# A change to a kernel

A Trainium2 kernel in raw Bass. Each change is traced through the code before it is run; then its result is given, and at the end why.

## The inputs

From the reference program:

~~~python
kernel_name = 'mk_xattn_seq_d4_seqx_r8_4ece1c'
~~~

The reference program's inputs, by name, type and shape:

~~~text
x: float32 [4, 256, 160]
ctx_768: float32 [4, 512, 96]
L0_xattn_Wq: float32 [160, 160]
L0_xattn_Wk: float32 [96, 160]
L0_xattn_Wv: float32 [96, 160]
L0_xattn_Wo: float32 [160, 160]
L0_xattn_bo: float32 [160]
L1_xattn_n1_g: float32 [160]
L1_xattn_n1_b: float32 [160]
L1_xattn_q1: float32 [160, 160]
L1_xattn_k1: float32 [160, 160]
L1_xattn_v1: float32 [160, 160]
L1_xattn_o1_w: float32 [160, 160]
L1_xattn_o1_b: float32 [160]
L1_xattn_n2_g: float32 [160]
L1_xattn_n2_b: float32 [160]
L1_xattn_q2: float32 [160, 160]
L1_xattn_k2: float32 [96, 160]
L1_xattn_v2: float32 [96, 160]
L1_xattn_o2_w: float32 [160, 160]
L1_xattn_o2_b: float32 [160]
L1_xattn_n3_g: float32 [160]
L1_xattn_n3_b: float32 [160]
L1_xattn_ff_w1: float32 [160, 1280]
L1_xattn_ff_b1: float32 [1280]
L1_xattn_ff_w2: float32 [640, 160]
L1_xattn_ff_b2: float32 [160]
L2_xattn_Wq: float32 [160, 160]
L2_xattn_Wk: float32 [96, 160]
L2_xattn_Wv: float32 [96, 160]
L2_xattn_Wq_ca: float32 [4, 160]
L2_xattn_Wk_ca: float32 [96, 160]
L2_xattn_Wv_ca: float32 [96, 160]
L2_xattn_Wout: float32 [160, 160]
L2_xattn_b_out: float32 [160]
L3_xattn_n1_g: float32 [160]
L3_xattn_n1_b: float32 [160]
L3_xattn_q1: float32 [160, 160]
L3_xattn_k1: float32 [160, 160]
L3_xattn_v1: float32 [160, 160]
L3_xattn_o1_w: float32 [160, 160]
L3_xattn_o1_b: float32 [160]
L3_xattn_n2_g: float32 [160]
L3_xattn_n2_b: float32 [160]
L3_xattn_q2: float32 [160, 160]
L3_xattn_k2: float32 [96, 160]
L3_xattn_v2: float32 [96, 160]
L3_xattn_o2_w: float32 [160, 160]
L3_xattn_o2_b: float32 [160]
L3_xattn_n3_g: float32 [160]
L3_xattn_n3_b: float32 [160]
L3_xattn_ff_w1: float32 [160, 1280]
L3_xattn_ff_b1: float32 [1280]
L3_xattn_ff_w2: float32 [640, 160]
L3_xattn_ff_b2: float32 [160]
~~~

## The kernel

This version passes the check below. Parts that the changes do not touch are left out, as marked.

~~~python
from contextlib import ExitStack
import numpy as np
import concourse.bass as bass
from concourse import mybir
F32 = mybir.dt.float32
FR = mybir.dt.float32r
ALU = mybir.AluOpType
ACT = mybir.ActivationFunctionType
AX = mybir.AxisListType
B, SQ, D = 4, 256, 160
SK, C = 512, 96
P = 128
TQ = SQ // P
D2 = D - P
FF = 4 * D
FC = FF // P
NCA = 4
# ... lines 18 to 20 left out
ATT = {
    0: dict(kind="cross", H=20, dh=8, sr=32, nq=SQ, nk=SK, hps=2, hpm=1),
    1: dict(kind="self", H=20, dh=8, sr=32, nq=SQ, nk=SQ, hps=2, hpm=2),
    2: dict(kind="cross", H=20, dh=8, sr=32, nq=SQ, nk=SK, hps=2, hpm=1),
    3: dict(kind="enc", H=8, dh=20, sr=64, nq=SQ, nk=NENC, hps=2, hpm=1),
    4: dict(kind="ca", H=8, dh=20, sr=64, nq=C, nk=SQ, hps=4, hpm=2),
    5: dict(kind="self", H=20, dh=8, sr=32, nq=SQ, nk=SQ, hps=2, hpm=2),
# ... lines 28 to 39 stand in the diff
W_MAIN = {"q0": (0, 160), "o0": (160, 320), "q3": (320, 480), "o3": (480, 640)}
W_BLOCK = {"qkv": (0, 480), "o1": (480, 640), "q2": (640, 800), "o2": (800, 960), "w1": (960, 2240)}
W_CTX = {0: (0, 320), 3: (320, 640), "ca": (640, 960)}
BIAS = {0: 0, 1: 1, 2: 2, "ff1": 3, 3: 4, 5: 5, 6: 6, "ff3": 7}
LNS = {1: 0, 2: 1, "ff1": 2, 5: 3, 6: 4, "ff3": 5}
def chunk_rows(nk, c):
    return min(P, nk - P * c)
def q_tiles(u):
    return [(t, P) for t in range(TQ)] if ATT[u]["nq"] == SQ else [(TQ, ATT[u]["nq"])]
# ... lines 49 to 56 left out
def background(ph, b):
    def ctx_keys(u):
        s = []
        for pair in range(2):
            s += [("kv_proj", u, b, t) for t in (2 * pair, 2 * pair + 1)]
            s += [("k_tr", u, b, pair, gg) for gg in range(3 if ATT[u]["sr"] == 32 else 2)]
        return s
    def queries(u):
        n = 3 if ATT[u]["sr"] == 32 else 2
        return [("m_zero", u, b), ("q_proj", u, b)] + [("q_tr", u, b, gg) for gg in range(n)]
    def own_keys(u):
        return ([("m_zero", u, b)] + [("qkv_proj", u, b, t) for t in range(TQ)] + [("k_tr", u, b, 0, gg) for gg in range(3)]
                + [("q_tr", u, b, gg) for gg in range(3)])
# ... lines 70 to 91 stand in the diff
    keys, rest = background(-1, b + 2)[0]
    return [last + [keys], [rest]]
def plan():
    quads, slots, span = [], [], {}
    for r in range(PAIRS):
        for ph, us in enumerate(PHASES):
            for b in (2 * r, 2 * r + 1):
                first = len(slots)
                for u in us:
                    a = ATT[u]
                    n_c = -(-a["nk"] // P)
                    for qd in range(a["H"] // 4):
# ... lines 104 to 108 left out
                        quads.append(dict(n=n, b=b, u=u, qd=qd, start=start, n_c=n_c, first=start == first,
                                          slots=list(range(start, len(slots))),
                                          items=[(t, rows, list(range(h, h + a["hpm"])))
                                                 for h in range(4 * qd, 4 * qd + 4, a["hpm"]) for t, rows in q_tiles(u)]))
                span[ph, b] = (first, len(slots))
    due = {}
    def put(s, rank, step):
        due[step] = (s, rank, len(due))
# ... lines 117 to 142 left out
    stages = []
    for lo, hi, parts, after in windows:
        hi -= M_LEAD + FIRST_W + K_LEAD + 1
        steps = [s for lists in parts for s in spread_lists(lists)]
        for i, s in enumerate(steps):
            put(lo + (i * max(hi - lo, 1)) // len(steps), 4, s)
        stages += [(after, lists) for lists in parts]
    for s in range(total):
# ... lines 151 to 185 stand in the diff
                if slots[s]["c"] == c:
                    pv_of[s] = ("pv", q["n"], c)
    def needs(step):
# ... lines 189 to 195 stand in the diff
        if kind == "negm":
            return [("max", step[1], len(quads[step[1]]["items"]) - 1)]
        if kind == "mtr":
            return [("negm", step[1])]
# ... lines 200 to 202 left out
        if kind == "pv":
            return ([("st", max(s for s in quads[step[1]]["slots"] if slots[s]["c"] == step[2]))]
                    + ([("oev", step[1] - 1)] if step[1] and step[2] == 0 else []))
        if kind == "oev":
            return [("pv", step[1], quads[step[1]]["n_c"] - 1)]
        if kind == "kv_proj":
# ... lines 209 to 218 stand in the diff
            return [("o_nat", step[1], step[2], i) for i in range(1 if step[1] == 3 else 3)]
        if kind == "o_proj":
# ... lines 221 to 229 stand in the diff
            return [("ff_g", *step[1:], i) for i in range(3)]
        if kind == "ff_o":
            return [("ff_a", *step[1:], i) for i in range(3)]
# ... lines 233 to 250 stand in the diff
            need = needs(step)
# ... lines 252 to 281 stand in the diff
    print("PLAN", clock)
# ... lines 283 to 293 stand in the diff
def parts_of(u, i):
    if u == 4:
        return [(qd, 0, C) for qd in range(2)]
    if u == 3:
        return [(qd, t, P) for t in range(TQ) for qd in range(2)]
    return [(qd, i, P) for qd in range(4)] if i < 2 else [(4, t, P) for t in range(TQ)]
def build(nc, io):
    order, quads, slots = plan()
    value, seen, turn, uses = {}, {}, {}, 0
    for step in order:
        kinds = {step[0]}
        if step[0] == "pv" and step[2] == -(-ATT[quads[step[1]]["u"]]["nk"] // P) - 1:
            kinds.add("pv_last")
        for name, by in SIGNALS.items():
            if kinds & by:
# ... lines 309 to 315 stand in the diff
    with ExitStack() as ctx:
        def sb(name, shape, dt=F32):
            return ctx.enter_context(nc.sbuf_tensor(name, shape, dt))
        def sem(name):
            return ctx.enter_context(nc.semaphore(name))
# ... lines 321 to 327 stand in the diff
        wb2 = sb("wb2", [D2, 2240])
        wbc = sb("wbc", [C, 320])
        wc = sb("wc", [C, 960])
# ... lines 331 to 341 left out
        def two(name, shape, dt=F32):
# ... lines 343 to 356 left out
        qs20 = two("qs20", [P, TQ, 20, 32], FR)
        qs8 = two("qs8", [P, TQ + 1, 8, 64], FR)
# ... lines 359 to 363 left out
        kbd = two("kbd", [P, 32])
        kbd2 = two("kbd2", [D2, 32])
        vbd = two("vbd", [32, D])
# ... lines 367 to 373 stand in the diff
        mv = sb("mv", [P, TQ, 2])
        rstd = sb("rstd", [P, TQ])
        rinv = sb("rinv", [P, 4, 20])
        cT = sb("cT", [P, C])
        cT2 = sb("cT2", [D2, C])
        cq = sb("cq", [P, C])
        cq2 = sb("cq2", [D2, C])
        cs = sb("cs", [C, 32])
# ... lines 382 to 389 stand in the diff
        s_blk = [sem(f"block_weights{i}") for i in range(2 * PAIRS)]
        s_used = sem("probs_used")
        dve_link = sem("dve_link")
        act_link = sem("act_link")
        pool_link = sem("pool_link")
        s_out = sem("stored")
        s_w = sem("weights_in")
        s_setup = sem("setup_done")
        def of(u):
            return P // ATT[u]["sr"]
        def region(u, h):
# ... lines 401 to 409 stand in the diff
                for s in quads[step[1]]["slots"]:
                    if slots[s]["c"] == step[2]:
                        if slots[s]["last"]:
# ... lines 413 to 422 left out
        def taken(eng, step):
            b, k = turn[step]
            eng.wait_ge(spare_taken[b], k + 1)
        def query_stack(u, b):
            return qs20[b] if ATT[u]["sr"] == 32 else qs8[b]
# ... lines 428 to 432 left out
        with nc.Block() as block:
            @block.sync
            def _(sp):
                for dst, src in ((ident, "ident"), (wc, "w_ctx"), (wm, "w_main"), (wm2, "w_main2"), (cols, "cols"),
                                 (cols2, "cols2"), (wqca, "w_qca"), (spread, "spread"), (kmask, "kmask"),
                                 (kmask2, "kmask2"), (vmask, "vmask")):
                    sp.dma_start(dst[:, :], io[src]).then_inc(s_w, 16)
                sp.dma_start(bias[:, :], io["bias"].broadcast_to([P, 8 * D])).then_inc(s_w, 16)
                sp.wait_ge(s_w, 12 * 16)
            @block.scalar
            def _(act):
                act.wait_ge(s_w, 12 * 16)
                nc.scalar.activation(identr[:, :], ident[:, :], ACT.Copy).then_inc(s_setup, 1)
# ... lines 446 to 452 stand in the diff
                nc.vector.memset(v8[0][:, :, :, 20:21], 1.0)
                nc.vector.memset(v8[1][:, :, :, 20:21], 1.0).then_inc(s_setup, 1)
            @block.gpsimd
            def _(pool):
# ... lines 457 to 462 left out
        with nc.Block() as block:
            @block.sync
            def _(sp):
                def block_weights(k):
                    for dst, src in ((wb, "w_blk"), (wb2, "w_blk2"), (wbc, "w_blkc")):
                        sp.dma_start(dst[:, :], io[src][k % 2]).then_inc(s_blk[k], 16)
                def context_in(b):
                    sp.dma_start(ctx_n[b][:, :, :], io["ctx"][b].rearrange("(t r) c -> r t c", r=P)).then_inc(s_in[b], 16)
                def last_rows_in(b):
                    sp.dma_start(ca_n[b][:, :], io["ctx"][b][NENC:SK, :]).then_inc(s_ca[b], 16)
                for b in range(B):
                    if b < 2:
                        context_in(b)
                    sp.dma_start(x[b][:, :, :], io["x"][b].rearrange("(t r) d -> r t d", r=P)).then_inc(s_in[b], 16)
# ... lines 477 to 479 left out
                for step in order:
                    if step[0] == "kdma":
                        n = step[1]
                        u, b, qd = quads[n]["u"], quads[n]["b"], quads[n]["qd"]
                        a = ATT[u]
# ... lines 485 to 494 stand in the diff
                            sp.dma_start(ring[rows, n % RING, region(u, h), 0:a["nk"]].bitcast(F32),
                                         dense_keys(u, b, g)[rows, 0:a["nk"]]).then_inc(ring_in[n % RING], 16)
# ... lines 497 to 505 stand in the diff
                    elif step[0] == "store":
# ... lines 507 to 512 stand in the diff
                def take(step):
                    b, k = turn[step]
                    if k:
                        pe.wait_ge(spare_taken[b], k)
# ... lines 517 to 520 left out
                for step in order:
                    kind = step[0]
                    if kind == "st":
# ... lines 524 to 529 left out
                        if s >= N_ST:
                            pe.wait_ge(S["probs_ready"], slot_value("probs_ready", s - N_ST))
                        kr = chunk_rows(a["nk"], c)
# ... lines 533 to 536 left out
                        mm.then_inc(S["scores_full"], 1)
                    elif kind == "max":
                        _, n, i = step
                        u, b = quads[n]["u"], quads[n]["b"]
                        a = ATT[u]
                        t, rows, heads = quads[n]["items"][i]
                        if i == 0:
                            last = [s for s in order if s[0] == "q_tr" and s[1] == u and s[2] == b][-1]
                            taken(pe, last)
                            pe.wait_ge(ring_in[n % RING], 16 * ring_dmas[n])
                        o = value["max_full", step] - 1
                        if o >= N_MX:
                            pe.wait_ge(S["max_taken"], o - N_MX + 1)
                        tt = 0 if t == TQ else t
                        for j, h in enumerate(heads):
                            mm = pe.matmul(mx_ps[o % N_MX][0:rows, j * a["nk"]:(j + 1) * a["nk"]],
# ... lines 553 to 555 left out
                    elif kind == "mtr":
# ... lines 557 to 560 left out
                        pe.wait_ge(S["negm_ready"], value["negm_ready", ("negm", n)])
# ... lines 562 to 568 left out
                    elif kind == "pv":
                        _, n, c = step
# ... lines 571 to 576 left out
                        if c == 0 and qd == 0:
                            last = [s for s in order if s[0] in ("kv_proj", "qkv_proj", "x_keys") and
                                    (s[1:3] == (u, b) if s[0] != "x_keys" else (u == 4 and s[1] == b))][-1]
                            pe.wait_ge(S["k_high"], value["k_high", last])
                        kr = chunk_rows(a["nk"], c)
# ... lines 582 to 587 left out
                                               start=(c == 0), stop=(c == -(-a["nk"] // P) - 1), tile_position=(0, 32 * j))
# ... lines 589 to 599 left out
                    elif kind == "kv_proj":
                        _, u, b, t = step
# ... lines 602 to 606 left out
                        kr = chunk_rows(ATT[u]["nk"], t)
                        w = wbc[:, :] if u in (2, 6) else wc[:, W_CTX[u][0]:W_CTX[u][1]]
                        pe.matmul(bank[0:kr, 0:320], ctxT[b][:, t * P:t * P + kr], w, start=True, stop=True).then_inc(full, 1)
                    elif kind == "k_tr":
                        _, u, b, pr, gg = step
                        bank, full = take(step)
                        if u == 4:
                            pe.wait_ge(S["x_split"], value["x_split", ("x_keys", b)])
# ... lines 615 to 620 left out
                        ks = ks20 if ATT[u]["sr"] == 32 else ks8
                        ng = ATT[u]["H"] // of(u)
                        for k, g in enumerate(range(2 * gg, min(2 * gg + 2, ng))):
                            for t in range(2):
                                kr = chunk_rows(ATT[u]["nk"], 2 * pr + t)
# ... lines 626 to 628 left out
                        mm.then_inc(full, 1)
                    elif kind == "h_tr":
                        _, tag, b = step
# ... lines 632 to 638 stand in the diff
                            pe.transpose(bank[:, t * P:(t + 1) * P], src[:, t, 0:P], ident[:, :])
                            mm = pe.matmul(bank[0:D2, SQ + t * P:SQ + (t + 1) * P], src[:, t, P:D], ident[:, :], start=True, stop=True)
                        mm.then_inc(full, 1)
                    elif kind == "q_proj":
                        _, u, b = step
# ... lines 644 to 653 left out
                    elif kind == "qkv_proj":
                        _, u, b, t = step
# ... lines 656 to 660 left out
                    elif kind == "ca_q":
# ... lines 662 to 664 left out
                        pe.matmul(bank[0:C, 0:D], ca_n[b][:, :], wqca[:, :], start=True, stop=True).then_inc(full, 1)
                    elif kind == "q_tr":
                        _, u, b, gg = step
# ... lines 668 to 673 left out
                        if gg == 0:
                            pe.wait_ge(S["m_zeroed"], value["m_zeroed", ("m_zero", u, b)])
# ... lines 676 to 723 left out
                    elif kind == "ff_o":
                        _, tag, b = step
# ... lines 726 to 740 left out
                    elif kind == "c_tr":
# ... lines 742 to 745 left out
                        pe.matmul(bank[0:D2, P:P + C], natc[:, P:D], ident[0:C, 0:C], start=True, stop=True).then_inc(full, 1)
                    elif kind == "c_q":
# ... lines 748 to 751 left out
                        two_part(bank[0:D2, P:P + C], wm[:, a + P:a + D], wm2[:, a + P:a + D], cT[:, :], cT2[:, :]).then_inc(full, 1)
                    elif kind == "c_s":
                        b = step[1]
                        bank, full = take(step)
                        taken(pe, ("c_q", b))
                        taken(pe, ("ca_kv", b))
                        two_part(bank[0:C, 0:32], cq[:, :], cq2[:, :], kbd[b][:, :], kbd2[b][:, :]).then_inc(full, 1)
# ... lines 759 to 765 stand in the diff
                        bank, full = take(step)
                        taken(pe, ("c_p", b))
                        pe.matmul(bank[:, 0:SQ], vbd[b][:, 0:P], cpT[:, :], start=True, stop=True)
                        pe.matmul(bank[0:D2, SQ:2 * SQ], vbd[b][:, P:D], cpT[:, :], start=True, stop=True).then_inc(full, 1)
            def filled(eng, step):
                b, k = turn[step]
                eng.wait_ge(spare_full[b], k + 1)
                return sp_ps[b], spare_taken[b]
# ... lines 774 to 778 left out
            def _(act):
# ... lines 780 to 784 left out
                for step in order:
                    kind = step[0]
                    if kind == "st":
                        s = step[1]
                        a = ATT[slots[s]["u"]]
                        act.wait_ge(S["scores_full"], s + 1)
                        if s >= N_P:
                            act.wait_ge(*used_after[s - N_P])
                        kr = chunk_rows(a["nk"], slots[s]["c"])
# ... lines 794 to 796 left out
                    elif kind == "oev":
# ... lines 798 to 801 left out
                        nc.scalar.activation(dst, pv_ps[:, 0:ATT[u]["nq"]], ACT.Copy).then_inc(S["out_taken"], 1)
                    elif kind == "ctx_tr":
# ... lines 804 to 807 left out
                        nc.scalar.activation(ctxT[b][:, :], bank[0:C, :], ACT.Copy).then_inc(free, 1)
# ... lines 809 to 858 left out
                    elif kind in ("c_tr", "c_q"):
# ... lines 860 to 862 left out
                        nc.scalar.activation(dst2[:, :], bank[0:D2, P:P + C], ACT.Copy).then_inc(free, 1)
# ... lines 864 to 866 left out
                    elif kind == "q_proj":
# ... lines 868 to 870 left out
                        split_high(query_stack(u, b), 0, TQ, P, dh, "q", bank[:, 0:TQ * D]).then_inc(S["q_high"], 1)
                    elif kind == "ca_q":
                        b = step[1]
                        bank, free = filled(act, step)
                        split_high(qs8[b], TQ, TQ + 1, C, 20, "q", bank[0:C, 0:D]).then_inc(S["q_high"], 1)
                    elif kind == "q_tr":
                        _, u, b, gg = step
# ... lines 878 to 884 left out
                    elif kind == "ff_g":
                        _, tag, b, i = step
                        bank, free = filled(act, step)
                        for k, m in enumerate(range(2 * i, min(2 * i + 2, FC))):
                            c = 12 + (0 if tag == "ff1" else 10) + FC + m
                            ins = nc.scalar.activation(gate[:, m, :], bank[:, k * SQ:(k + 1) * SQ], ACT.Identity, bias=cols[:, c:c + 1])
                        ins.then_inc(free, 1)
                    elif kind == "gelu":
                        _, tag, b = step
                        for i in (1, 2):
                            taken(act, ("ff_g", tag, b, i))
                        nc.scalar.activation(gate[:, :, :], gate[:, :, :], ACT.Gelu).then_inc(S["gate_ready"], 1)
                    elif kind == "c_s":
                        taken(act, step)
                        nc.scalar.activation(cs[:, :], cs[:, :], ACT.Exp, scale=20.0 ** -0.5).then_inc(S["c_exp"], 1)
            @block.vector
            def _(dve):
                links = [0]
                def link(ins):
                    links[0] += 1
                    ins.then_inc(dve_link, 1)
                    dve.wait_ge(dve_link, links[0])
                def split_low(stack, t0, t1, rows, dh, which, src):
                    lo = dh if which == "k" else 2 * dh
# ... lines 909 to 914 stand in the diff
                        _, n, i = step
                        u, b = quads[n]["u"], quads[n]["b"]
                        a = ATT[u]
                        t, rows, heads = quads[n]["items"][i]
# ... lines 919 to 923 left out
                    elif kind == "negm":
# ... lines 925 to 928 left out
                        t0, t1, rows = tiles[0][0], tiles[-1][0] + 1, tiles[0][1]
                        dve.wait_ge(S["max_taken"], value["max_taken", ("max", n, len(quads[n]["items"]) - 1)])
                        m = mx[b][0:rows, t0:t1, 4 * qd:4 * qd + 4]
                        st = query_stack(u, b)[0:rows, t0:t1, 4 * qd:4 * qd + 4, :]
# ... lines 933 to 936 left out
                    elif kind == "mtr":
                        n = step[1]
                        u, b, qd = quads[n]["u"], quads[n]["b"], quads[n]["qd"]
                        bank, done = filled(dve, step)
                        g0, g1 = 4 * qd // of(u), (4 * qd + 4) // of(u)
# ... lines 942 to 973 stand in the diff
                        nc.vector.bn_stats(stats[:, 0, :], x[b][:, 0, :])
# ... lines 975 to 981 stand in the diff
                        ins.then_inc(S["xn_ready"], 1)
                    elif kind == "o_nat":
                        _, u, b, i = step
                        bank, done = filled(dve, step)
                        parts = parts_of(u, i)
                        rows, dh, nh = parts[0][2], ATT[u]["dh"], 4 * len(parts)
# ... lines 988 to 997 left out
                        if u in (3, 4) or i < 2:
                            nc.vector.tensor_tensor(out, v[:, :, 0:dh], inv, ALU.mult).then_inc(done, 1)
                        else:
                            for t in range(TQ):
                                ins = nc.vector.tensor_tensor(nat[b][:, t, P:D].rearrange("p (h d) -> p h d", d=dh),
                                                              v[:, 4 * t:4 * t + 4, 0:dh], inv[:, 4 * t:4 * t + 4, :], ALU.mult)
                            ins.then_inc(done, 1)
                    elif kind in ("o_proj", "ff_o"):
                        _, u, b = step
                        bank, done = filled(dve, step)
                        dve.wait_ge(S["x_biased"], value["x_biased", ("x_bias", u, b)])
                        nc.vector.tensor_tensor(x[b][:, :, :].rearrange("p t d -> p (t d)"), bank[:, 0:TQ * D],
                                                xb[b][:, :, :].rearrange("p t d -> p (t d)"), ALU.add).then_inc(done, 1)
                    elif kind == "ff_a":
                        _, tag, b, i = step
                        bank, done = filled(dve, step)
                        dve.wait_ge(S["gate_ready"], value["gate_ready", ("gelu", tag, b)])
                        for k, m in enumerate(range(2 * i, min(2 * i + 2, FC))):
                            c = 12 + (0 if tag == "ff1" else 10) + m
                            ins = nc.vector.scalar_tensor_tensor(out=gate[:, m, :], in0=bank[:, k * SQ:(k + 1) * SQ],
                                                                 scalar=cols[:, c:c + 1], in1=gate[:, m, :],
                                                                 op0=ALU.add, op1=ALU.mult)
                        ins.then_inc(done, 1)
                    elif kind == "ca_kv":
                        b = step[1]
                        bank, done = filled(dve, step)
                        for dst, mask, k in ((kbd[b], kmask, bank[:, 0:NCA]), (kbd2[b], kmask2, bank[0:D2, 8:8 + NCA])):
                            rows = mask.shape[0]
# ... lines 1026 to 1028 left out
                        nc.vector.tensor_tensor(vbd[b][:, :], bank[0:32, 64:64 + D], vmask[:, :], ALU.mult).then_inc(done, 1)
                    elif kind == "c_s":
                        bank, done = filled(dve, step)
                        v = bank[0:C, 0:32].rearrange("p (h k) -> p h k", h=8)
                        cv = cs[:, :].rearrange("p (h k) -> p h k", h=8)
# ... lines 1034 to 1040 stand in the diff
                    elif kind == "c_o":
                        b = step[1]
                        bank, done = filled(dve, step)
                        taken(dve, ("o_tr", 3, b))
                        nc.vector.tensor_tensor(hT[b][:, :], bank[:, 0:SQ], hT[b][:, :], ALU.add)
                        nc.vector.tensor_tensor(hT2[b][:, :], bank[0:D2, SQ:2 * SQ], hT2[b][:, :], ALU.add).then_inc(done, 1)
            @block.gpsimd
            def _(pool):
                links = 6
                for step in order:
                    kind = step[0]
                    if kind == "ln":
                        pool.wait_ge(S["var_ready"], value["var_ready", step])
                        links += 1
# ... lines 1055 to 1060 stand in the diff
                            taken(pool, (*ROWS_FROM[tag], b))
                        else:
                            pool.wait_ge(s_in[b], 2 * 16)
                            if b >= 2:
                                taken(pool, ("ff_o", "ff3", b - 2))
                        c = BIAS[tag] * D
                        nc.gpsimd.tensor_tensor(xb[b][:, :, :], x[b][:, :, :],
                                                bias[:, c:c + D].unsqueeze(1).broadcast_to([P, TQ, D]), ALU.add).then_inc(S["x_biased"], 1)
                    elif kind == "m_zero":
                        _, u, b = step
# ... lines 1071 to 1077 left out
                        nc.gpsimd.memset(query_stack(u, b)[:, tiles[0][0]:tiles[-1][0] + 1, :, 3 * dh:3 * dh + 2].bitcast(F32), 0.0).then_inc(S["m_zeroed"], 1)
# ... lines 1079 to 1118 left out
~~~

## The check

Each version is built for the chip and then run in the instruction-level simulator with its race detector on. The run must end, and the outputs must be finite and agree with the reference within bounds. A version can fail by a data race, a semaphore race, a deadlock, NaN or inf, wrong values, a read of memory that it has not written, or a refusal by the build. The simulator fills memory that was never written with NaN and refuses most reads of bytes that still belong to an earlier tile. The race detector takes semaphore waits and drains, with what follows from them, as order. Queue order serves between TensorE's matmuls and transposes, except in the row-tile case below; on another engine it does not order a compute instruction's write after an earlier compute instruction's read, whatever the distance. It also counts as data races, when nothing orders them, two engines on one PSUM bank and 32-partition quadrant, reads included; two matmuls from different row tiles of one tiling mode into one bank and quadrant; and two Pool instructions in which different Q7 cores both read or both write the same 16 partitions, the cores being counted from each operand's start partition. A wait on an engine's compute instruction covers its earlier compute instructions. Most reads of SBUF or PSUM bytes last written under another tensor's name are refused, padding included.

## Change 1, to the kernel above

~~~diff
--- before.py
+++ after.py
@@ -28,12 +28,13 @@
     6: dict(kind="cross", H=20, dh=8, sr=32, nq=SQ, nk=SK, hps=2, hpm=1),
 }
 PHASES = [(0,), (1,), (2,), (4, 3), (5,), (6,)]
-N_ST = 3
+N_ST = 2
+N_SP = 3
 N_MX = 2
 N_P = 6
 RING = 4
 PV_LAG = 2
-FIRST_W = 4
+FIRST_W = 6
 K_LEAD = 2
 TAIL = 20
 M_LEAD = 4
@@ -70,22 +71,22 @@
     def output(u):
         return [("o_nat", u, b, i) for i in range(3)] + [("o_tr", u, b), ("o_proj", u, b)]
     def feed(tag):
-        return ([("ln", tag, b), ("x_bias", tag, b), ("h_tr", tag, b)] + [("ff_g", tag, b, i) for i in range(3)] + [("gelu", tag, b)]
+        return ([("ln", tag, b), ("x_bias", tag, b), ("norm", tag, b), ("h_tr", tag, b)] + [("ff_g", tag, b, i) for i in range(3)] + [("gelu", tag, b)]
                 + [("ff_a", tag, b, i) for i in range(3)] + [("ff_o", tag, b)])
     if ph == -1:
         return [[[("ctx_tr", b)] + ctx_keys(0), [("x_bias", 0, b), ("h_tr", 0, b)] + queries(0)]]
     if ph == 0:
-        return [[output(0) + [("ln", 1, b), ("x_bias", 1, b), ("h_tr", 1, b)] + own_keys(1)]]
+        return [[output(0) + [("ln", 1, b), ("x_bias", 1, b), ("norm", 1, b), ("h_tr", 1, b)] + own_keys(1)]]
     if ph == 1:
-        return [[output(1) + [("ln", 2, b), ("x_bias", 2, b), ("h_tr", 2, b)] + queries(2), ctx_keys(2)]]
+        return [[output(1) + [("ln", 2, b), ("x_bias", 2, b), ("norm", 2, b), ("h_tr", 2, b)] + queries(2), ctx_keys(2)]]
     if ph == 2:
         return [[output(2) + feed("ff1"), [("m_zero", 4, b), ("ca_q", b), ("q_tr", 4, b, 0)] + ctx_keys(3) + [("ca_kv", b)]],
                 [[("x_keys", b), ("k_tr", 4, b, 0, 0), ("k_tr", 4, b, 0, 1)], [("x_bias", 3, b), ("h_tr", 3, b)] + queries(3)]]
     if ph == 3:
-        return [[[("o_nat", 4, b, 0), ("c_tr", b), ("c_q", b), ("c_s", b), ("c_p", b)], [("o_nat", 3, b, 0), ("o_tr", 3, b)]],
-                [[("c_o", b), ("o_proj", 3, b), ("ln", 5, b), ("x_bias", 5, b), ("h_tr", 5, b)] + own_keys(5)]]
+        return [[[("o_nat", 4, b, 0), ("c_tr", b), ("c_q", b), ("c_s", b), ("c_norm", b), ("c_p", b)], [("o_nat", 3, b, 0), ("o_tr", 3, b)]],
+                [[("c_o", b), ("o_proj", 3, b), ("ln", 5, b), ("x_bias", 5, b), ("norm", 5, b), ("h_tr", 5, b)] + own_keys(5)]]
     if ph == 4:
-        return [[output(5) + [("ln", 6, b), ("x_bias", 6, b), ("h_tr", 6, b)] + queries(6), ctx_keys(6)]]
+        return [[output(5) + [("ln", 6, b), ("x_bias", 6, b), ("norm", 6, b), ("h_tr", 6, b)] + queries(6), ctx_keys(6)]]
     last = [output(6) + feed("ff3") + [("store", b)]]
     if b + 2 >= B:
         return [last]
@@ -151,35 +152,81 @@
         put(s, -1, ("st", s))
     order = simulate(quads, slots, due, stages)
     return order, quads, slots
+def dirty(quads, n):
+    return n >= RING and ATT[quads[n]["u"]]["sr"] == 32 and ATT[quads[n - RING]["u"]]["sr"] == 64
 def spread_lists(lists):
     return merge(*lists) if len(lists) == 2 else lists[0]
-COST = {
-    "kdma": (0, [("dma", 2400)]), "max": (243, [("dve", 600)]), "negm": (0, [("dve", 160)]), "mtr": (250, [("dve", 350)]),
-    "st": (238, [("act", 475)]), "pv": (524, []), "oev": (0, [("act", 264)]), "ctx_tr": (500, [("act", 600)]),
-    "kv_proj": (600, [("act", 500), ("dve", 235)]), "k_tr": (250, [("act", 418)]), "q_tr": (250, [("act", 415)]),
-    "q_proj": (1200, [("act", 436), ("dve", 310)]), "qkv_proj": (1800, [("act", 820), ("dve", 470)]),
-    "h_tr": (730, [("act", 690)]), "o_tr": (730, [("act", 690)]), "o_nat": (500, [("dve", 320)]),
-    "o_proj": (1200, [("dve", 402)]), "ln": (0, [("dve", 620), ("pool", 850), ("dve", 546)]), "x_bias": (0, [("pool", 821)]),
-    "m_zero": (0, [("pool", 340)]), "x_keys": (0, [("act", 1250), ("dve", 400)]), "ff_g": (1925, [("act", 720)]),
-    "ff_a": (1925, [("dve", 790)]), "gelu": (0, [("act", 3700)]), "ff_o": (3000, [("dve", 402)]), "ca_q": (300, [("act", 300), ("dve", 200)]),
-    "ca_kv": (350, [("dve", 300)]), "c_tr": (300, [("act", 250)]), "c_q": (700, [("act", 250)]),
-    "c_s": (130, [("dve", 150), ("act", 100), ("dve", 300)]), "c_p": (480, [("act", 260)]), "c_o": (960, [("dve", 600)]),
-    "store": (0, []),
-}
-HANDOFF = 70
+def cost(step, quads):
+    kind = step[0]
+    act = lambda *ns: [("act", sum(60 + 0.834 * n for n in ns))]
+    dve = lambda *ns: [("dve", sum(60 + 1.05 * n for n in ns))]
+    f32 = lambda n: 1.67 * n
+    if kind in ("kdma", "max", "negm", "mtr", "pv", "oev"):
+        q = quads[step[1]]
+        u = q["u"]
+        a = ATT[u]
+        dh, nq, nk, groups = a["dh"], a["nq"], a["nk"], 4 * a["sr"] // P
+    elif kind in ("kv_proj", "k_tr", "q_tr", "q_proj", "qkv_proj", "o_nat") and len(step) > 2:
+        a = ATT[step[1]]
+        n_g = a["H"] * a["sr"] // P
+    if kind == "kdma":
+        return 0, [("dma", 2400)]
+    if kind == "clear":
+        return 0, [("pool", 2400)]
+    if kind == "low":
+        return 0, dve(*{"kv_proj": [160], "qkv_proj": [160, 160], "q_proj": [320], "ca_q": [160]}[step[1][0]])
+    if kind == "max":
+        rows = a["hpm"] * nk
+        return 4 + 0.417 * rows, [("dve", 60 + 1.05 * rows)]
+    if kind == "negm":
+        return 0, [("dve", 160)]
+    if kind == "mtr":
+        return TR * groups * len(q_tiles(u)), dve(groups * nq)
+    if kind == "st":
+        return 218, act(512)
+    if kind == "pv":
+        return 4 * nq * 0.47, []
+    if kind == "oev":
+        return 0, act(nq)
+    if kind in ("k_tr", "q_tr"):
+        if step[1] == 4 and kind == "q_tr":
+            return 4 * TR, act(4 * C)
+        n = min(2, n_g - 2 * step[-1])
+        return 2 * n * TR, act(n * SQ)
+    if kind == "o_nat":
+        n = len(parts_of(step[1], step[3]))
+        return n * TR, dve(8 * n, 32 * n)
+    if kind in ("ff_g", "ff_a"):
+        n = min(2, FC - 2 * step[3])
+        return n * f32(2 * SQ), (act if kind == "ff_g" else dve)(*n * [SQ])
+    return {
+        "ctx_tr": (4 * TR, act(32, 512)), "kv_proj": (f32(320), act(320, 160)),
+        "q_proj": (f32(640), act(640)), "qkv_proj": (f32(960), act(320, 320, 160)),
+        "h_tr": (2 * TR + f32(256), act(256, 256)), "o_tr": (2 * TR + f32(256), act(256, 256)),
+        "o_proj": (f32(640), dve(320)), "ln": (0, dve(160, 160, 12) + [("pool", 880)]), "norm": (0, dve(200, 200)),
+        "x_bias": (0, [("pool", 821)]), "m_zero": (0, [("pool", 340)]), "x_keys": (0, act(640, 320) + dve(320)),
+        "gelu": (0, [("act", 3700)]), "ff_o": (f32(10 * D), dve(320)), "ca_q": (f32(160), act(320)),
+        "ca_kv": (350, dve(32, 32, 160)), "c_tr": (TR + f32(96), act(96, 96)), "c_q": (f32(4 * 96), act(96, 96)),
+        "c_s": (f32(64), dve(32, 32) + act(32)), "c_norm": (0, dve(32, 8, 32)), "c_p": (f32(256), act(256)), "c_o": (f32(512), dve(256, 256)),
+        "store": (0, []),
+    }[kind]
+TR = 109
+HANDOFF = 190
 DMA_LATENCY = 2000
 def simulate(quads, slots, due, stages):
-    streams = [[("st", s) for s in range(len(slots))], [], [], []]
+    streams = [[("st", s) for s in range(len(slots))], [], [], [], []]
     for q in quads:
         n = q["n"]
         streams[1] += [("kdma", n)] + [("max", n, i) for i in range(len(q["items"]))] + [("negm", n)]
         streams[2].append(("mtr", n))
+        if dirty(quads, n):
+            streams[4].append(("clear", n))
         streams[3] += [("pv", n, c) for c in range(q["n_c"])] + [("oev", n)]
     last_of, produced = {}, {}
     for step in due:
         if step[0] in ("k_tr", "q_tr"):
             last_of[step[:3]] = step
-    n_slots, pv_of = {}, {}
+    pv_of = {}
     for q in quads:
         for c in range(q["n_c"]):
             for s in q["slots"]:
@@ -189,7 +236,10 @@
         kind = step[0]
         if kind == "kdma":
             q = quads[step[1]]
-            return [last_of["k_tr", q["u"], q["b"]]] + ([("st", quads[q["n"] - RING]["slots"][-1])] if q["n"] >= RING else [])
+            return ([last_of["k_tr", q["u"], q["b"]]] + ([("st", quads[q["n"] - RING]["slots"][-1])] if q["n"] >= RING else [])
+                    + ([("clear", q["n"])] if dirty(quads, q["n"]) else []))
+        if kind == "clear":
+            return [("st", quads[step[1] - RING]["slots"][-1])]
         if kind == "max":
             q = quads[step[1]]
             return [last_of["q_tr", q["u"], q["b"]], ("kdma", q["n"])]
@@ -209,10 +259,11 @@
             return [("ctx_tr", step[2])]
         if kind == "k_tr":
             u, b, pr = step[1:4]
-            return [("x_keys", b)] if u == 4 else [("qkv_proj", u, b, 1)] if ATT[u]["kind"] == "self" else [("kv_proj", u, b, 2 * pr + 1)]
+            return [("x_keys", b)] if u == 4 else [("low", ("qkv_proj", u, b, 1))] if ATT[u]["kind"] == "self" else [("low", ("kv_proj", u, b, 2 * pr + 1))]
         if kind == "q_tr":
             u, b = step[1:3]
-            return [("ca_q", b) if u == 4 else ("qkv_proj", u, b, 1) if ATT[u]["kind"] == "self" else ("q_proj", u, b), ("m_zero", u, b)]
+            return [("low", ("ca_q", b) if u == 4 else ("qkv_proj", u, b, 1) if ATT[u]["kind"] == "self" else ("q_proj", u, b)),
+                    ("m_zero", u, b)]
         if kind in ("q_proj", "qkv_proj"):
             return [("h_tr", step[1], step[2])]
         if kind == "o_tr":
@@ -221,9 +272,13 @@
             return [("c_o", step[2]) if step[1] == 3 else ("o_tr", *step[1:]), ("x_bias", *step[1:])]
         if kind == "h_tr":
             tag, b = step[1:]
-            return [("ln", tag, b)] if tag in LNS else [("ff_o", "ff1", b)] if tag == 3 else []
+            return [("norm", tag, b)] if tag in LNS else [("ff_o", "ff1", b)] if tag == 3 else []
         if kind in ("ln", "x_bias"):
             return [(*ROWS_FROM[step[1]], step[2])] if step[1] else []
+        if kind == "norm":
+            return [("ln", *step[1:])]
+        if kind == "low":
+            return [step[1]]
         if kind in ("ff_g", "ff_a"):
             return [("h_tr", *step[1:3])]
         if kind == "gelu":
@@ -233,18 +288,18 @@
         if kind == "x_keys":
             return [("ff_o", "ff1", step[1])]
         chain = {"c_tr": ("o_nat", 4, step[1], 0), "c_q": ("c_tr", step[1]), "c_s": ("c_q", step[1]),
-                 "c_p": ("c_s", step[1]), "c_o": ("c_p", step[1]), "store": ("ff_o", "ff3", step[1])}
+                 "c_norm": ("c_s", step[1]),
+                 "c_p": ("c_norm", step[1]), "c_o": ("c_p", step[1]), "store": ("ff_o", "ff3", step[1])}
         return [chain[kind]] if kind in chain else []
     clock = dict(pe=0, act=0, dve=0, pool=0, dma=0)
     done, order, uses, maxes = {}, [], [], []
-    stages = list(stages)
-    active = []
+    stages, active, active_low = list(stages), [], []
     heads = [list(x) for x in streams]
-    while any(heads) or stages or any(active):
+    while any(heads) or stages or any(active) or any(active_low):
         if not any(active) and stages and (stages[0][0] is None or stages[0][0] in done):
             active = [list(x) for x in stages.pop(0)[1]]
         best = None
-        for li in heads + active:
+        for li in heads + active + active_low:
             if not li:
                 continue
             step = li[0]
@@ -252,30 +307,29 @@
             if any(x not in done for x in need):
                 continue
             start = max([done[x] for x in need], default=0)
-            if step[0] == "st" and slots[step[1]]["n"] is not None:
-                start = max(start, 0)
-            if step[0] == "kdma" or COST[step[0]][0] == 0:
-                start = max(start, 0)
-            if step[0] in SPARE and len(uses) > 1:
-                start = max(start, done[uses[-2]])
+            if step[0] in SPARE and len(uses) >= N_SP:
+                if uses[-N_SP] not in done:
+                    continue
+                start = max(start, done[uses[-N_SP]])
             if step[0] == "max" and len(maxes) >= N_MX:
                 start = max(start, done[maxes[-N_MX]])
-            key = (max(start, clock["pe"]), due[step]) if COST[step[0]][0] else (max(start, clock["pe"]), (-10**6, 0, 0))
+            key = (max(start, clock["pe"]), due.get(step)) if cost(step, quads)[0] else (max(start, clock["pe"]), (-10**6, 0, 0))
             if best is None or key < best[0]:
                 best = (key, start, li, step)
         key, start, li, step = best
         li.pop(0)
         order.append(step)
-        pe, after = COST[step[0]]
-        if step[0] in ("ff_g", "ff_a") and step[3] == 2:
-            pe, after = pe // 2, [(after[0][0], after[0][1] // 2)]
+        pe, after = cost(step, quads)
         t = start
         if pe:
             t = clock["pe"] = max(start, clock["pe"]) + pe
         for eng, ns in after:
             t = clock[eng] = max(t + HANDOFF, clock[eng]) + ns
         done[step] = t + (DMA_LATENCY if step[0] == "kdma" else HANDOFF)
-        if step[0] in SPARE:
+        if step[0] in LOW:
+            uses.append(("low", step))
+            active_low.append([("low", step)])
+        elif step[0] in SPARE:
             uses.append(step)
         if step[0] == "max":
             maxes.append(step)
@@ -283,11 +337,12 @@
     return order
 SPARE = {"ctx_tr", "kv_proj", "k_tr", "q_proj", "q_tr", "qkv_proj", "o_nat", "o_tr", "o_proj", "h_tr", "ff_g", "ff_a",
          "ff_o", "ca_q", "ca_kv", "c_tr", "c_q", "c_s", "c_p", "c_o", "mtr"}
+LOW = {"kv_proj", "qkv_proj", "q_proj", "ca_q"}
 SIGNALS = {
     "scores_full": {"st"}, "probs_ready": {"st"}, "max_full": {"max"}, "max_taken": {"max"}, "negm_ready": {"negm"},
     "out_full": {"pv_last"}, "out_taken": {"oev"}, "k_high": {"kv_proj", "x_keys", "qkv_proj"}, "x_split": {"x_keys"},
-    "q_high": {"q_proj", "ca_q"}, "m_zeroed": {"m_zero"}, "x_biased": {"x_bias"}, "var_ready": {"ln"},
-    "rstd_ready": {"ln"}, "xn_ready": {"ln"}, "gate_ready": {"gelu"}, "c_exp": {"c_s"}, "c_probs": {"c_s"},
+    "q_high": {"q_proj", "ca_q"}, "m_zeroed": {"m_zero"}, "cleared": {"clear"}, "x_biased": {"x_bias"}, "var_ready": {"ln"},
+    "rstd_ready": {"ln"}, "xn_ready": {"norm"}, "gate_ready": {"gelu"}, "c_exp": {"c_s"}, "c_probs": {"c_norm"},
 }
 ROWS_FROM = {1: ("o_proj", 0), 2: ("o_proj", 1), "ff1": ("o_proj", 2), 3: ("ff_o", "ff1"), 5: ("o_proj", 3),
              6: ("o_proj", 5), "ff3": ("o_proj", 6)}
@@ -309,7 +364,7 @@
                 seen[name] = seen.get(name, 0) + 1
                 value[name, step] = seen[name]
         if step[0] in SPARE:
-            turn[step] = (uses % 2, uses // 2)
+            turn[step] = (uses % N_SP, uses // N_SP)
             uses += 1
     def slot_value(name, s):
         return value[name, ("st", s)]
@@ -321,7 +376,7 @@
         st_ps = [ctx.enter_context(nc.psum_tensor(f"st_ps{i}", [P, 512], F32)) for i in range(N_ST)]
         mx_ps = [ctx.enter_context(nc.psum_tensor(f"mx_ps{i}", [P, 512], F32)) for i in range(N_MX)]
         pv_ps = ctx.enter_context(nc.psum_tensor("pv_ps", [P, 512], F32))
-        sp_ps = [ctx.enter_context(nc.psum_tensor(f"sp_ps{i}", [P, 512], F32)) for i in range(2)]
+        sp_ps = [ctx.enter_context(nc.psum_tensor(f"sp_ps{i}", [P, 512], F32)) for i in range(N_SP)]
         wm = sb("wm", [P, 640])
         wm2 = sb("wm2", [D2, 640])
         wb = sb("wb", [P, 3040])
@@ -367,7 +422,6 @@
         ks20 = sb("ks20", [P, 2, 20, 32], FR)
         ks8 = sb("ks8", [P, 2, 8, 64], FR)
         ring = sb("ring", [P, RING, 4, SK], FR)
-        zeros = sb("zeros", [P, SK])
         probs = sb("probs", [P, N_P, 512])
         gate = sb("gate", [P, FC, SQ])
         stats = sb("stats", [P, TQ, 6])
@@ -382,8 +436,8 @@
         cmax = sb("cmax", [C, 8])
         cpT = sb("cpT", [32, SQ])
         S = {name: sem(name) for name in SIGNALS}
-        spare_full = [sem(f"spare_full{i}") for i in range(2)]
-        spare_taken = [sem(f"spare_taken{i}") for i in range(2)]
+        spare_full = [sem(f"spare_full{i}") for i in range(N_SP)]
+        spare_taken = [sem(f"spare_taken{i}") for i in range(N_SP)]
         ring_in = [sem(f"ring_in{i}") for i in range(RING)]
         s_in = [sem(f"inputs_in{b}") for b in range(B)]
         s_ca = [sem(f"last_rows_in{b}") for b in range(B)]
@@ -401,9 +455,7 @@
             return h % 4 if of(u) == 4 else 2 * (h % 2) + h % 4 // 2
         def key_op(n, h):
             return ring[:, n % RING, region(quads[n]["u"], h), :]
-        def dirty(n):
-            return n >= RING and of(quads[n]["u"]) == 4 and of(quads[n - RING]["u"]) == 2
-        ring_dmas = {n: sum(8 if dirty(m) else 4 for m in range(n % RING, n + 1, RING)) for n in range(len(quads))}
+        ring_dmas = {n: 4 * (n // RING + 1) for n in range(len(quads))}
         used_after, count = {}, 0
         for step in order:
             if step[0] == "pv":
@@ -446,7 +498,6 @@
             @block.vector
             def _(dve):
                 nc.vector.memset(ring[:, :, :, :].bitcast(F32), 0.0)
-                nc.vector.memset(zeros[:, :], 0.0)
                 nc.vector.memset(pv_ps[:, :], 0.0)
                 nc.vector.memset(v20[0][:, :, :, 8:9], 1.0)
                 nc.vector.memset(v20[1][:, :, :, 8:9], 1.0)
@@ -485,10 +536,8 @@
                         taken(sp, [s for s in order if s[0] == "k_tr" and s[1] == u and s[2] == b][-1])
                         if n >= RING:
                             sp.wait_ge(S["scores_full"], quads[n - RING]["slots"][-1] + 1)
-                        if dirty(n):
-                            for r in range(4):
-                                other = slice(32 * (r ^ 1), 32 * (r ^ 1) + 32)
-                                sp.dma_start(ring[other, n % RING, r, :].bitcast(F32), zeros[other, :]).then_inc(ring_in[n % RING], 16)
+                        if dirty(quads, n):
+                            sp.wait_ge(S["cleared"], value["cleared", ("clear", n)])
                         for h in range(4 * qd, 4 * qd + 4):
                             j, g = h % of(u), h // of(u)
                             rows = slice(a["sr"] * j, a["sr"] * (j + 1))
@@ -497,9 +546,6 @@
                     elif step[0] == "ctx_tr" and step[1] + 2 < B:
                         taken(sp, step)
                         context_in(step[1] + 2)
-                    elif step[0] == "ca_q" and step[1] + 2 < B:
-                        taken(sp, step)
-                        last_rows_in(step[1] + 2)
                     elif step[0] == "ff_o" and step[2] % 2 == 1 and step != ("ff_o", "ff3", B - 1):
                         taken(sp, step)
                         block_weights(2 * (step[2] // 2) + (1 if step[1] == "ff1" else 2))
@@ -507,6 +553,9 @@
                         b = step[1]
                         taken(sp, ("ff_o", "ff3", b))
                         sp.dma_start(io["out"][b].rearrange("(t r) d -> r t d", r=P), x[b][:, :, :]).then_inc(s_out, 16)
+                        if b + 2 < B:
+                            taken(sp, ("ca_q", b))
+                            last_rows_in(b + 2)
                 sp.wait_ge(s_out, 16 * B)
             @block.tensor
             def _(pe):
@@ -632,7 +681,7 @@
                         bank, full = take(step)
                         src = nat[b] if tag in LNS else x[b]
                         if tag in LNS:
-                            pe.wait_ge(S["xn_ready"], value["xn_ready", ("ln", tag, b)])
+                            pe.wait_ge(S["xn_ready"], value["xn_ready", ("norm", tag, b)])
                         elif tag == 3:
                             taken(pe, ("ff_o", "ff1", b))
                         for t in range(TQ):
@@ -759,7 +808,7 @@
                     elif kind == "c_p":
                         b = step[1]
                         bank, full = take(step)
-                        pe.wait_ge(S["c_probs"], value["c_probs", ("c_s", b)])
+                        pe.wait_ge(S["c_probs"], value["c_probs", ("c_norm", b)])
                         pe.matmul(bank[0:32, 0:SQ], cs[:, :], spread[:, :], start=True, stop=True).then_inc(full, 1)
                     elif kind == "c_o":
                         b = step[1]
@@ -909,6 +958,27 @@
                     high = stack[0:rows, t0:t1, :, 0:dh].rearrange("p t h d -> p (t h) d").bitcast(F32)
                     out = stack[0:rows, t0:t1, :, lo:lo + dh].rearrange("p t h d -> p (t h) d")
                     return nc.vector.tensor_tensor(out, src.rearrange("p (h d) -> p h d", d=dh), high, ALU.subtract)
+                def step_low(step):
+                    bank, done = filled(dve, step)
+                    if step[0] == "kv_proj":
+                        _, u, b, t = step
+                        dve.wait_ge(S["k_high"], value["k_high", step])
+                        kr = chunk_rows(ATT[u]["nk"], t)
+                        ks = ks20 if ATT[u]["dh"] == 8 else ks8
+                        ins = split_low(ks, t % 2, t % 2 + 1, kr, ATT[u]["dh"], "k", bank[0:kr, 0:D])
+                    elif step[0] == "qkv_proj":
+                        _, u, b, t = step
+                        dve.wait_ge(S["k_high"], value["k_high", step])
+                        split_low(ks20, t, t + 1, P, 8, "k", bank[:, D:2 * D])
+                        ins = split_low(qs20[b], t, t + 1, P, 8, "q", bank[:, 0:D])
+                    elif step[0] == "ca_q":
+                        dve.wait_ge(S["q_high"], value["q_high", step])
+                        ins = split_low(qs8[step[1]], TQ, TQ + 1, C, 20, "q", bank[0:C, 0:D])
+                    else:
+                        _, u, b = step
+                        dve.wait_ge(S["q_high"], value["q_high", step])
+                        ins = split_low(query_stack(u, b), 0, TQ, P, ATT[u]["dh"], "q", bank[:, 0:TQ * D])
+                    ins.then_inc(done, 1)
                 for step in order:
                     kind = step[0]
                     if kind == "max":
@@ -942,32 +1012,12 @@
                         nq = ATT[u]["nq"]
                         nc.vector.tensor_copy(query_op(u, b)[:, g0:g1, :].rearrange("p g q -> p (g q)"),
                                               bank[:, 0:(g1 - g0) * nq]).then_inc(done, 1)
-                    elif kind == "kv_proj":
-                        _, u, b, t = step
-                        bank, done = filled(dve, step)
-                        dve.wait_ge(S["k_high"], value["k_high", step])
-                        kr = chunk_rows(ATT[u]["nk"], t)
-                        ks = ks20 if ATT[u]["dh"] == 8 else ks8
-                        split_low(ks, t % 2, t % 2 + 1, kr, ATT[u]["dh"], "k", bank[0:kr, 0:D]).then_inc(done, 1)
-                    elif kind == "qkv_proj":
-                        _, u, b, t = step
-                        bank, done = filled(dve, step)
-                        dve.wait_ge(S["k_high"], value["k_high", step])
-                        split_low(ks20, t, t + 1, P, 8, "k", bank[:, D:2 * D])
-                        split_low(qs20[b], t, t + 1, P, 8, "q", bank[:, 0:D]).then_inc(done, 1)
+                    elif kind == "low":
+                        step_low(step[1])
                     elif kind == "x_keys":
                         b = step[1]
                         dve.wait_ge(S["k_high"], value["k_high", step])
                         split_low(ks8, 0, TQ, P, 20, "k", x[b][:, :, :].rearrange("p t d -> p (t d)")).then_inc(S["x_split"], 1)
-                    elif kind in ("q_proj", "ca_q"):
-                        b = step[-1]
-                        bank, done = filled(dve, step)
-                        dve.wait_ge(S["q_high"], value["q_high", step])
-                        if kind == "ca_q":
-                            split_low(qs8[b], TQ, TQ + 1, C, 20, "q", bank[0:C, 0:D]).then_inc(done, 1)
-                        else:
-                            u = step[1]
-                            split_low(query_stack(u, b), 0, TQ, P, ATT[u]["dh"], "q", bank[:, 0:TQ * D]).then_inc(done, 1)
                     elif kind == "ln":
                         _, tag, b = step
                         taken(dve, (*ROWS_FROM[tag], b))
@@ -975,7 +1025,9 @@
                         link(nc.vector.bn_stats(stats[:, 1, :], x[b][:, 1, :]))
                         nc.vector.bn_aggr(mv[:, 0, :], stats[:, 0, :])
                         nc.vector.bn_aggr(mv[:, 1, :], stats[:, 1, :]).then_inc(S["var_ready"], 1)
-                        dve.wait_ge(S["rstd_ready"], value["rstd_ready", step])
+                    elif kind == "norm":
+                        _, tag, b = step
+                        dve.wait_ge(S["rstd_ready"], value["rstd_ready", ("ln", tag, b)])
                         for t in range(TQ):
                             ins = nc.vector.tensor_scalar(nat[b][:, t, :], x[b][:, t, :], mv[:, t, 0:1], rstd[:, t:t + 1],
                                                           ALU.subtract, ALU.mult)
@@ -1034,7 +1086,10 @@
                         spread_h = cmax[:, :].unsqueeze(2).broadcast_to([C, 8, NCA])
                         link(nc.vector.tensor_reduce(cmax[:, :], v, AX.X, ALU.max))
                         nc.vector.tensor_tensor(cv, v, spread_h, ALU.subtract).then_inc(done, 1)
-                        dve.wait_ge(S["c_exp"], value["c_exp", step])
+                    elif kind == "c_norm":
+                        cv = cs[:, :].rearrange("p (h k) -> p h k", h=8)
+                        spread_h = cmax[:, :].unsqueeze(2).broadcast_to([C, 8, NCA])
+                        dve.wait_ge(S["c_exp"], value["c_exp", ("c_s", step[1])])
                         link(nc.vector.tensor_reduce(cmax[:, :], cv, AX.X, ALU.add))
                         link(nc.vector.reciprocal(cmax[:, :], cmax[:, :]))
                         nc.vector.tensor_tensor(cv, cv, spread_h, ALU.mult).then_inc(S["c_probs"], 1)
@@ -1055,6 +1110,10 @@
                         nc.gpsimd.tensor_scalar(rstd[:, :], mv[:, :, 1], EPS, None, ALU.add).then_inc(pool_link, 1)
                         pool.wait_ge(pool_link, links)
                         nc.gpsimd.tensor_tensor(rstd[:, :], rstd[:, :], halfpow[:, :], ALU.pow).then_inc(S["rstd_ready"], 1)
+                    elif kind == "clear":
+                        n = step[1]
+                        pool.wait_ge(S["scores_full"], quads[n - RING]["slots"][-1] + 1)
+                        nc.gpsimd.memset(ring[:, n % RING, :, :].bitcast(F32), 0.0).then_inc(S["cleared"], 1)
                     elif kind == "x_bias":
                         _, tag, b = step
                         if tag != 0:
~~~

### Trace

1. Hunks in order.
- Constants: `N_ST` 3 to 2, new `N_SP = 3`, `FIRST_W` 4 to 6. These touch PSUM banks and the plan.
- `background`: adds `norm` and `c_norm` steps.
- `dirty` moves to module level; `cost()` replaces `COST`; `TR` is new and `HANDOFF` changes.
- `simulate`: fifth stream of `clear`, new `needs`, spare gating on `uses[-N_SP]`, list `active_low`.
- `SIGNALS`: `cleared`, `xn_ready` from `norm`, `c_probs` from `c_norm`. `turn` is taken modulo 3.
- `sp_ps`, `spare_full` and `spare_taken` are sized by `N_SP`. `zeros` and its memset are dropped. `ring_dmas` is simplified.
- SP: the zero DMAs become a wait on `cleared`; `last_rows_in(b + 2)` moves from `ca_q` to `store`.
- PE: two changed keys. DVE: `step_low`, `norm` and `c_norm` become separate steps. Pool: `clear` memset of a ring slot.

2. PSUM space. Banks: `st_ps` 2, `mx_ps` 2, `pv_ps` 1, `sp_ps` 3, total 8 of 8, each [128, 512] fp32 = 2 KiB. It fits. SBUF shrinks by 2 KiB for `zeros`. Whether left-out lines still name `zeros` cannot be seen.

3. Does `cost()` evaluate for every step? `k_tr` with sr 32: n_g = 20·32/128 = 5, so gg 0, 1, 2 give n = 2, 2, 1. With sr 64: n_g = 4, giving 2 and 2. `("ca_q", b)` avoids the ATT branch. `low` indexes `step[1][0]`, and all four LOW kinds are present. The `ln` list adds two lists. Steps with zero PE cost (`low`, `clear`, `norm`, `c_norm`) take the constant key, so `due.get` returning None never enters a comparison for them. No Python failure is visible.

4. Can `simulate` stall with `best` None? A spare step is skipped if `uses[-3]` is not done, and that entry can only be a `("low", step)`. Its need is `[step[1]]`, set done when the step is picked, so the low is always eligible. No stall.

5. Bank rotation. Use j goes to bank j % 3, turn j // 3. Uses 0, 1, 2 skip the wait; use 3 on bank 0 waits `spare_taken[0] >= 1`. If use 0 is `kv_proj`, the increment comes in `step_low`, by `ins.then_inc(done, 1)`. In the order, use 3 is picked only when `uses[-3] = ("low", use 0)` is done, so DVE reaches the low before anything that depends on use 3. Each later use of a bank waits for the previous release, so ACT and DVE increments of one `spare_taken` are chained through PE. There is no semaphore race there.

6. Could some wait have relied on banks alternating between two? `gelu` does `for i in (1, 2): taken(act, ("ff_g", tag, b, i))`. With two banks, i = 0 shared its bank with i = 2; with three it does not. The producers are all ACT activations, and a wait on an engine's compute instruction covers its earlier compute instructions, so i = 0 is still covered by i = 2. The same holds for groups of `o_nat` and `ff_a` on DVE and of `q_tr` and `k_tr` on ACT.

7. `low` order within a pair. `k_tr` needs only `low` of tile 2·pr + 1. Can low of tile 2·pr come later on DVE? The two `done` times of `kv_proj` rise with the ACT clock, and on a tie the first list in `active_low` wins by `key < best[0]`. So low 0 goes first, and PE's wait on tile 1's release covers it. For `qkv_proj`, t = 0 and 1 behave alike.

8. Can a late `low` overwrite `ks20` under a reader, or ACT reach it too soon? The low waits `k_high` of its own step. The ACT write waits `filled`, hence PE's `kv_proj`, issued after the previous `k_tr` matmuls of the same list. PE completion order is program order, and the wait covers those reads. PSUM: ACT and DVE both read the spare bank, but DVE first waits `k_high` or `q_high`. The Trainium skill's PSUM page says two engines on one bank and quadrant collide, reads included; this wait separates them so long as the signal rides ACT's last read, on left-out lines for `kv_proj`.

9. `norm` apart from `ln`: `mv`, `rstd` and `stats` are single buffers. Could another `ln` come between? In every list the run is `ln, x_bias, norm`, only one parallel list holds an `ln`, and stages open only when `active` is empty. So no. `mv` read-after-write: `rstd_ready` follows `var_ready`, which rides the second `bn_aggr`. Next `ln`: `bn_aggr` writes `mv` after `link(...)` has waited on a later DVE instruction, covering norm's reads. Pool rewrites `rstd` after `var_ready` of the new `ln`, which also covers them. `stats` is rewritten after a norm that waited `rstd_ready`.

10. `c_norm`: it rebuilds `cv` and `spread_h`. `cmax` is rewritten after `c_exp`, which follows ACT's `taken` of the DVE subtract that read it. `c_p` waits `c_probs` under `("c_norm", b)`. The next `c_s` is filled by PE after `c_p`, so `cs` and `cmax` are free.

11. `clear`. Take the first quad of unit 5: the four quads numbered after the eight of (4, 3) over two batches are dirty. Pool waits `scores_full >= slots[-1] + 1` of quad n − 4, which is attached to PE's last read of that slot; earlier `max` matmuls are covered, and those had waited `ring_in`. The memset writes [128, 4, 512] fp32 in SBUF, legal for Pool. SP then waits `cleared` before its four DMAs. The value comes from `SIGNALS`; Pool issues clears in order.

12. `ring_dmas`: n = 0 gives 4, n = 4 gives 8, n = 9 gives 12; four DMAs per `kdma` at 16 each match `16 * ring_dmas[n]`. From sr 32 to sr 64 no clear is made: regions 0, 1 hold rows 0–63 and regions 2, 3 rows 64–127, and the old rows 32r to 32r+31 lie inside those halves, so they are overwritten up to `nk`. Zero rows stay zero.

13. `last_rows_in(b + 2)` in `store`: b = 0, 1 only. `taken(sp, ("ca_q", b))` protects `ca_n`. `store(0)` lies in an earlier stage than `ca_q` of batch 2, so PE's wait on that load is reachable.

14. Third spare bank starts as NaN. Does some use read what it did not write? Early uses read what they fill: `ctx_tr` has four transposes over [0:C, :], `h_tr` both parts, `k_tr` with nk = 512 all columns. Ragged chunks come in unit 3, long after every bank has held full-width data. No NaN read follows.

15. Weighing: no fault was met in printed lines. The riskiest new access is the DVE `split_low` in a detached `low` step, writing stacks and reading a spare bank; it is closed by `dve.wait_ge(S["k_high"], value["k_high", step])` and by `uses[-N_SP] not in done`. Residual risk lies in left-out ACT and `o_nat` lines whose same-engine hazards might depend on the old order. The forecast is a pass.

Verdict before the run: it passes the check (chance of passing: 78 in 100).

### Result

The version passed the check.

## Why change 1 passed

A near version failed with a data race:

~~~text
RaceCondition: Serialization hazard (Pool instruction with Q7 core 0 writing SBUF partitions 32-47 then Pool instruction with Q7 core 2 writing SBUF partitions 32-47): the earlier instruction is Pool instruction #51 and engine Pool is only synchronized with Pool instructions through #46 when the current instruction issues; two Q7 cores both reading, or both writing, the same 16 SBUF partitions at the same time can corrupt data and hang the Pool engine (seen on trn2 hardware). Make the Pool engine wait for the earlier instruction's completion before it issues the current one.
Earlier instruction:
[cut]
~~~

From that version to this one:

~~~diff
--- before.py
+++ after.py
@@ -537,4 +537,6 @@
                         if n >= RING:
                             sp.wait_ge(S["scores_full"], quads[n - RING]["slots"][-1] + 1)
+                        if dirty(quads, n):
+                            sp.wait_ge(S["cleared"], value["cleared", ("clear", n)])
                         for h in range(4 * qd, 4 * qd + 4):
                             j, g = h % of(u), h // of(u)
@@ -592,6 +594,4 @@
                             taken(pe, last)
                             pe.wait_ge(ring_in[n % RING], 16 * ring_dmas[n])
-                            if dirty(quads, n):
-                                pe.wait_ge(S["cleared"], value["cleared", ("clear", n)])
                         o = value["max_full", step] - 1
                         if o >= N_MX:
@@ -1114,8 +1114,5 @@
                         n = step[1]
                         pool.wait_ge(S["scores_full"], quads[n - RING]["slots"][-1] + 1)
-                        for r in range(4):
-                            other = slice(32 * (r ^ 1), 32 * (r ^ 1) + 32)
-                            ins = nc.gpsimd.memset(ring[other, n % RING, r, :].bitcast(F32), 0.0)
-                        ins.then_inc(S["cleared"], 1)
+                        nc.gpsimd.memset(ring[:, n % RING, :, :].bitcast(F32), 0.0).then_inc(S["cleared"], 1)
                     elif kind == "x_bias":
                         _, tag, b = step
~~~

The riskiest new access is the Pool `clear`. It holds because `nc.gpsimd.memset(ring[:, n % RING, :, :].bitcast(F32), 0.0)` starts at partition 0, as do the other printed Pool operands (`rstd[:, :]`, `xb[b][:, :, :]`, `query_stack(u, b)[:, ...]`). Each Q7 core then keeps the same 16 partitions, 16k to 16k+15, from one instruction to the next.

The near version cleared `ring[other, n % RING, r, :]`. For r = 0, `other` is 32 to 63, so core 0 writes 32-47. An instruction starting at 0 has core 2 there. The message names exactly those cores and partitions. Instruction #51 is likely the r = 0 memset; the later one is not named. Cores are counted from the operand's start partition by the check, and the message gives the hazard. The skill's GPSIMD page adds that consecutive Pool instructions are no barrier between cores.

The whole-slot memset also covers the rows that keys go into, which the four partial ones left alone. `sp.wait_ge(S["cleared"], value["cleared", ("clear", n)])` therefore stands before the key DMAs. PE is covered through `ring_in`. Without that SP wait, zeros and keys would be unordered (not run). Earlier PE reads are closed by `pool.wait_ge(S["scores_full"], quads[n - RING]["slots"][-1] + 1)`.

On a chip. No chip run of this version is shown, and a pass in the simulator leaves that open.

The trace in hindsight. The forecast was right. Step 11 traced the waits around `clear` on both sides, but it passed the memset only as "legal for Pool" and never compared its start partition with those of the neighbouring Pool instructions, the risk that the near version met.

Step 6 is false in "With two banks, i = 0 shared its bank with i = 2": `turn` counts every `SPARE` use, and an `mtr` can fall between, so the bank was never fixed. Its conclusion stands, since ACT's later increment covers i = 0.

Recounted and sound: 8 banks, 8 quads of (4, 3) and four dirty quads for each pair of batches, `ring_dmas` 4, 8 and 12. Steps 8, 13 and 14 lean partly on left-out lines; the pass settles those doubts in the simulator only.

To carry over. When clearing moves onto Pool, compare each memset's start partition with those of the Pool instructions around it, since the cores are counted from there. If the clear is widened to rows that a DMA fills, check that the DMA's issuer waits for it.
